# Moving the fourth row block's absolute sums of each adjacency group from the Scalar engine to the Vector engine, with the waits and ordering this needs

A Trainium2 kernel in raw Bass, reviewed for correctness before it was run.

## The reference

~~~python
import numpy as np
import jax
import jax.numpy as jnp
def _softmax(x, axis=-1):
    return jax.nn.softmax(x, axis=axis)
def _gelu(x):
    return jax.nn.gelu(x, approximate=True)
def _silu(x):
    return jax.nn.silu(x)
def _sigmoid(x):
    return jax.nn.sigmoid(x)
def _layernorm(x, axis=-1, eps=1e-05):
    m = jnp.mean(x, axis=axis, keepdims=True)
    v = jnp.var(x, axis=axis, keepdims=True)
    return (x - m) / jnp.sqrt(v + eps)
def _scatter_add(tgt, idx, src, axis=0):
    return tgt.at[idx].add(src)
def _segment_sum(src, seg, n):
    return jax.ops.segment_sum(src, seg, n)
kernel_name = 'mk_adj_preln_d2_adj_r2_b048bf'
def setup_inputs(seed: int=0):
    np.random.seed(seed)
    _w = jnp.asarray
    def _rec_inputs():
        import jax
        import jax.numpy as jnp
        _gk = jax.random.key(seed)
        x = -0.0002928 + 1 * jax.random.normal(jax.random.fold_in(_gk, 1), (2048, 256), jnp.float32)
        _a = jax.random.bernoulli(jax.random.fold_in(_gk, 2), 0.000976562, (2048, 2048))
        _a = jnp.logical_or(_a, jnp.swapaxes(_a, -1, -2))
        _a = jnp.logical_or(_a, jnp.eye(2048, dtype=bool))
        _af = _a.astype(jnp.float32)
        _af = _af * jax.random.uniform(jax.random.fold_in(_gk, 3), (2048, 2048), jnp.float32, 0.05, 0.00012207)
        adj = _af
        return (x, adj)
    x, adj = _rec_inputs()
    def _L0_gnn_setup():
        import jax, jax.numpy as jnp
        import numpy as np
        N = 4096
        INPUT_DIM = 256
        HIDDEN_DIM = 128
        def gcn_layer(adj, x, w):
            return jax.nn.relu(adj @ (x @ w))
        key = jax.random.key(seed)
        ks = jax.random.split(key, 8)
        scale = 0.05
        X = jax.random.normal(ks[0], (N, INPUT_DIM), dtype=jnp.float32)
        adj_ = jax.random.uniform(ks[1], (N, N), dtype=jnp.float32) / N
        dims = [(INPUT_DIM, HIDDEN_DIM), (HIDDEN_DIM, HIDDEN_DIM), (HIDDEN_DIM, HIDDEN_DIM // 2), (HIDDEN_DIM // 2, HIDDEN_DIM), (HIDDEN_DIM, HIDDEN_DIM), (HIDDEN_DIM, INPUT_DIM)]
        Ws = [jax.random.normal(ks[2 + i], d, dtype=jnp.float32) * scale for i, d in enumerate(dims)]
        return {'X': X, 'adj_': adj_, 'W1': Ws[0], 'W2': Ws[1], 'W3': Ws[2], 'W4': Ws[3], 'W5': Ws[4], 'W6': Ws[5]}
    _L0_gnn_all = _L0_gnn_setup()
    _L0_gnn_in = {k: v for k, v in _L0_gnn_all.items() if k in ('W1', 'W2', 'W3', 'W4', 'W5', 'W6')}
    del _L0_gnn_all
    def _L1_gnn_setup():
        import jax, jax.numpy as jnp
        import numpy as np
        N = 4096
        IN_F = 256
        OUT_F = 256
        key = jax.random.key(seed)
        k1, k2, k3 = jax.random.split(key, 3)
        x = jax.random.normal(k1, (N, IN_F), dtype=jnp.float32)
        adj = jax.random.uniform(k2, (N, N), dtype=jnp.float32)
        W = jax.random.normal(k3, (IN_F, OUT_F), dtype=jnp.float32) * 0.1
        return {'x': x, 'adj': adj, 'W': W}
    _L1_gnn_all = _L1_gnn_setup()
    _L1_gnn_in = {k: v for k, v in _L1_gnn_all.items() if k in ('W',)}
    del _L1_gnn_all
    return {'x': x, 'adj': adj, 'L0_gnn_W1': _L0_gnn_in['W1'], 'L0_gnn_W2': _L0_gnn_in['W2'], 'L0_gnn_W3': _L0_gnn_in['W3'], 'L0_gnn_W4': _L0_gnn_in['W4'], 'L0_gnn_W5': _L0_gnn_in['W5'], 'L0_gnn_W6': _L0_gnn_in['W6'], 'L1_gnn_W': _L1_gnn_in['W']}
def reference(x, adj, L0_gnn_W1, L0_gnn_W2, L0_gnn_W3, L0_gnn_W4, L0_gnn_W5, L0_gnn_W6, L1_gnn_W):
    import jax
    import jax.numpy as jnp
    def _L0_gnn_ref(X, adj_, W1, W2, W3, W4, W5, W6):
        import jax, jax.numpy as jnp
        import numpy as np
        N = 4096
        INPUT_DIM = 256
        HIDDEN_DIM = 128
        def gcn_layer(adj, x, w):
            return jax.nn.relu(adj @ (x @ w))
        z = gcn_layer(adj_, X, W1)
        z = gcn_layer(adj_, z, W2)
        z = gcn_layer(adj_, z, W3)
        z = gcn_layer(adj_, z, W4)
        z = gcn_layer(adj_, z, W5)
        z = gcn_layer(adj_, z, W6)
        return z
    def _L1_gnn_ref(x, adj, W):
        import jax, jax.numpy as jnp
        import numpy as np
        N = 4096
        IN_F = 256
        OUT_F = 256
        n = adj.shape[0]
        adj_hat = adj + jnp.eye(n, dtype=adj.dtype)
        degree = adj_hat.sum(axis=1)
        d_inv_sqrt = degree ** (-0.5)
        adj_norm = d_inv_sqrt[:, None] * adj_hat * d_inv_sqrt[None, :]
        return jax.nn.relu(adj_norm @ x @ W)
    h = jnp.maximum(_layernorm(x, axis=-1), 0.0)
    x = x + _L0_gnn_ref(h, adj, L0_gnn_W1, L0_gnn_W2, L0_gnn_W3, L0_gnn_W4, L0_gnn_W5, L0_gnn_W6)
    h = jnp.maximum(_layernorm(x, axis=-1), 0.0)
    x = x + _L1_gnn_ref(h, adj, L1_gnn_W)
    return x
_drawn_inputs = setup_inputs
def setup_inputs(seed=0):
    import zlib
    import numpy as np
    out = dict(_drawn_inputs(seed))
    spreads = {}
    factors = {'L0_gnn_W1': 8.0,
     'L0_gnn_W2': 8.0,
     'L0_gnn_W3': 8.0,
     'L0_gnn_W4': 8.0,
     'L0_gnn_W5': 8.0,
     'L0_gnn_W6': 8.0}
    for name, (base, spread) in spreads.items():
        noise = np.random.default_rng([zlib.crc32(name.encode()), seed]).standard_normal(out[name].shape)
        drawn = base * np.exp(spread * noise) if base else spread * noise
        out[name] = jnp.asarray(drawn.astype(out[name].dtype))
    for name, factor in factors.items():
        out[name] = (out[name] * factor).astype(out[name].dtype)
    return out
~~~

## The kernel before

This version passed the check below.

Parts that the change does not touch are left out, as marked.

~~~python
from contextlib import ExitStack
import concourse.bass as bass
from concourse import mybir
P = 128
F32 = mybir.dt.float32
F16 = mybir.dt.float16
I32 = mybir.dt.int32
ALU = mybir.AluOpType
ACT = mybir.ActivationFunctionType
AX = mybir.AxisListType
RMAX = bass.bass_isa.ReduceOp.max
EXPONENT = 0x7F800000
TINY = 1e-30
TO_HALF = 2.0 ** -14
EPS = 1e-5
def adjacency_net(nc, x, adj, w1, w2, w3, w4, w5, w6, w7, out):
    N, D = x.shape
    NC = N // P
    H = w1.shape[1]
    Q = w3.shape[1]
    IT = 512
    G = N // IT
    CG = IT // P
    LN_BOUND = float(D) ** 0.5
    assert D == 2 * P and H == P and 2 * Q == P and NC == G * CG
    x_v = x.rearrange("(c p) f -> p c f", p=P)
    out_v = out.rearrange("(c p) f -> p c f", p=P)
    with ExitStack() as ctx:
        def sb(name, shape, dt):
            return ctx.enter_context(nc.sbuf_tensor(name, shape, dt))
        def sem(name):
            return ctx.enter_context(nc.semaphore(name))
        at_hi = sb("at_hi", [P, NC, N], F16)
        at_lo = sb("at_lo", [P, NC, N], F16)
        ring = sb("ring", [P, CG, N], F32)
        xs = sb("xs", [P, NC, D], F32)
        z_hi = sb("z_hi", [P, 2, NC, P], F16)
        z_lo = sb("z_lo", [P, 2, NC, P], F16)
        wts = sb("wts", [P, 5 * P + Q], F32)
        w6s = sb("w6s", [P, D], F32)
        w7s = sb("w7s", [P, 2, D], F32)
        zT = sb("zT", [P, IT], F32)
        eye = sb("eye", [P, P], F32)
        eye16 = sb("eye16", [P, P], F16)
        eye2 = sb("eye2", [P, Q], F32)
        ones = sb("ones", [P, P], F32)
        ones16 = sb("ones16", [P, 1], F16)
        stat = sb("stat", [P, CG, 6], F32)
        mv = sb("mv", [P, NC, 2], F32)
        var = sb("var", [P, NC], F32)
        half = sb("half", [P, NC], F32)
        rstd = sb("rstd", [P, NC], F32)
        nbias = sb("nbias", [P, NC], F32)
        rowsum = sb("rowsum", [P, NC], F32)
        rowmax = sb("rowmax", [P, NC], F32)
        t16 = sb("t16", [P, NC], F32)
        ainv = sb("ainv", [P, NC], F32)
        ascale = sb("ascale", [P, NC], F32)
        cnorm = sb("cnorm", [P, 8], F32)
        R = sb("R", [P, 1], F32)
        K = sb("K", [P, 8], F32)
        zmax = sb("zmax", [P, 8], F32)
        gmax = sb("gmax", [P, 8], F32)
        bnd = sb("bnd", [P, 8], F32)
        zinv = sb("zinv", [P, 8], F32)
        zmul = sb("zmul", [P, 8], F32)
        tab = sb("tab", [P, 8, NC], F32)
        dcol = sb("dcol", [P, NC], F32)
        dY = sb("dY", [P, NC], F32)
        dO = sb("dO", [P, NC], F32)
        wmax = sb("wmax", [P, 2], F32)
        wall = sb("wall", [P, 2], F32)
        winv = sb("winv", [P, 2], F32)
        wmul = sb("wmul", [P, 2], F32)
        ginv = sb("ginv", [P, 1], F32)
        gmul = sb("gmul", [P, 1], F32)
# ... lines 77 to 85 left out
        S = ring[:, 0, :]
        S16 = ring[:, 3, :].bitcast(F16).rearrange("p (s n) -> p s n", s=2)
        late = ring[:, 3, :].bitcast(F16)
        w7h = late[:, 0:4 * D].rearrange("p (s h n) -> p s h n", s=2, h=2)
        w6h = late[:, 4 * D:6 * D].rearrange("p (s n) -> p s n", s=2)
        gT = late[:, 6 * D:6 * D + 4 * IT].rearrange("p (h s n) -> p h s n", h=2, s=2)
        gsrc = (ring[:, 1, 0:IT], zT[:, :])
        x6 = ring[:, 0, 0:CG * D].rearrange("p (c f) -> p c f", c=CG)
        pT = ring[:, 1, 0:IT]
        tmp = ring[:, 1, IT:IT + CG * D].rearrange("p (c f) -> p c f", c=CG)
        y1 = ring[:, 2, :].bitcast(F16).rearrange("p (s c f) -> p s c f", s=2, c=NC)
        junk = z_lo[:, 1, :, :].rearrange("p c f -> p (c f)")
        acc = ctx.enter_context(nc.psum_tensor("acc", [P, G * IT], F32))
        work = ctx.enter_context(nc.psum_tensor("work", [P, G, IT], F32))
        work2 = work[:, 0:2, :].rearrange("p b n -> p (b n)").rearrange("p (c f) -> p c f", c=CG)
        last4 = [acc[:, 2 * IT:2 * IT + D], acc[:, 3 * IT:3 * IT + D], work[:, 2, 0:D], work[:, 3, 0:D]]
        x_in = [sem(f"x_in{g}") for g in range(G)]
        row_in = [sem(f"row_in{s}") for s in range(CG)]
        w_in = sem("w_in")
        w_late = sem("w_late")
        consts = sem("consts")
        eyes = sem("eyes")
        absw_done = sem("absw_done")
        norm_mm = sem("norm_mm")
        norm_read = sem("norm_read")
        dve_step = sem("dve_step")
        pool_step = sem("pool_step")
        ln_var = sem("ln_var")
        ln_pow = sem("ln_pow")
        ln_ready = sem("ln_ready")
        h_first = sem("h_first")
        h_done = sem("h_done")
        hT_mm = sem("hT_mm")
        hT_done = sem("hT_done")
        z_mm = sem("z_mm")
        z_act = sem("z_act")
        z_split = sem("z_split")
        abs_done = sem("abs_done")
        max_done = sem("max_done")
        a_scale = sem("a_scale")
        t_mm = sem("t_mm")
        a_hi = sem("a_hi")
        a_lo = sem("a_lo")
        acc_done = sem("acc_done")
        t_ready = sem("t_ready")
        z_scale = sem("z_scale")
        zmax1 = sem("zmax1")
        zmax_done = sem("zmax_done")
        gmax_done = sem("gmax_done")
        mid_mm = sem("mid_mm")
        mid_relu = sem("mid_relu")
        deg_dve = sem("deg_dve")
        deg_pool = sem("deg_pool")
        deg_split = sem("deg_split")
        deg_mm = sem("deg_mm")
        deg_sum = sem("deg_sum")
        deg_pow = sem("deg_pow")
        wmax_done = sem("wmax_done")
        w_split = sem("w_split")
        g_hi = sem("g_hi")
# ... lines 146 to 153 left out
        WDMAS = 6
        WARM = (12, 5, 2)
        block = ctx.enter_context(nc.Block())
        def hT_places(g):
            return (hT[:, CG * g:CG * g + CG, :],
                    acc[:, (g % 2) * 2 * IT:(g % 2 + 1) * 2 * IT].rearrange("p (c n) -> p c n", c=CG))
        @block.sync
        def _(sp):
            def load_x(g):
                sp.dma_start(xs[:, CG * g:CG * g + CG, :], x_v[:, CG * g:CG * g + CG, :]).then_inc(x_in[g], 16)
            load_x(0)
            load_x(1)
            for dst, src in ((W1, w1.rearrange("(h p) n -> p h n", p=P)), (W2, w2), (W3, w3), (W5, w5),
                             (W4[0:Q, :], w4), (W4[Q:P, :], w4)):
                sp.dma_start(dst, src).then_inc(w_in, 16)
            load_x(2)
            load_x(3)
            for s in range(CG):
                sp.dma_start(ring[:, s, :], adj[s * P:(s + 1) * P, :]).then_inc(row_in[s], 16)
            sp.dma_start(w6s[:, :], w6).then_inc(w_late, 16)
            sp.dma_start(w7s[:, :, :], w7.rearrange("(h p) n -> p h n", p=P)).then_inc(w_late, 16)
            for g in range(1, G):
                for s in range(CG):
                    sp.wait_ge(t_mm, g * 16 + (4 * s - 12))
                    sp.wait_ge(abs_done, g * 4 + (s - 3))
                    sp.dma_start(ring[:, s, :], adj[g * IT + s * P:g * IT + (s + 1) * P, :]).then_inc(row_in[s], 16)
            stores = [CG * g for g in range(G)] + [NC - 2, NC - 1, NC]
            for c, d in zip(stores, stores[1:]):
                sp.wait_ge(o_done, d)
                sp.dma_start(out_v[:, c:d, :], xs[:, c:d, :]).then_inc(stored, 16)
            sp.wait_ge(stored, 16 * (len(stores) - 1))
        @block.gpsimd
        def _(pool):
            nc.gpsimd.memset(half[:, :], -0.5).then_inc(consts, 1)
            nc.gpsimd.memset(ones[:, :], 1.0).then_inc(consts, 1)
            nc.gpsimd.memset(eye[:, :], 0.0).then_inc(pool_step, 1)
            pool.wait_ge(pool_step, 1)
            nc.gpsimd.affine_select(out=eye[:, :], in_=eye[:, :], compare_op=ALU.not_equal, fill=1.0, base=0,
                                    pattern=[[-1, P]], channel_multiplier=1).then_inc(consts, 1)
            pool.wait_ge(consts, 3)
            for g in range(G):
                pool.wait_ge(ln_var, g + 1)
                c = slice(CG * g, CG * g + CG)
                nc.gpsimd.tensor_tensor(rstd[:, c], var[:, c], half[:, c], ALU.pow).then_inc(ln_pow, 1)
                pool.wait_ge(ln_pow, g + 1)
                nc.gpsimd.tensor_tensor(nbias[:, c], t16[:, c], rstd[:, c], ALU.mult).then_inc(ln_ready, 1)
            for b in range(NC):
                pool.wait_ge(abs_done, b + 1)
                nc.gpsimd.partition_all_reduce(rowmax[:, b:b + 1], rowsum[:, b:b + 1], P,
                                               RMAX).then_inc(max_done, 1)
            pool.wait_ge(zmax_done, 1)
            nc.gpsimd.partition_all_reduce(gmax[:, 1:2], zmax[:, 1:2], P, RMAX).then_inc(gmax_done, 1)
            pool.wait_ge(a_lo, 4 * NC)
            nc.gpsimd.memset(S[:, 0:N // 2], 0.0).then_inc(deg_pool, 1)
            for l in range(4):
                pool.wait_ge(zmax_done, l + 2)
                nc.gpsimd.partition_all_reduce(gmax[:, l + 2:l + 3], zmax[:, l + 2:l + 3], P,
                                               RMAX).then_inc(gmax_done, 1)
                if l == 0:
                    pool.wait_ge(wmax_done, 1)
                    nc.gpsimd.partition_all_reduce(wall[:, :], wmax[:, :], P, RMAX).then_inc(wmax_done, 1)
                if l == 3:
                    break
                first, count = ((0, 8), (8, 4), (12, 4))[l]
                with pool.Fori(first, first + count) as c:
                    for n, part in enumerate((at_hi, at_lo)):
                        pool.wait_ge(deg_pool, c * 2 + (n + 1))
                        nc.gpsimd.tensor_tensor(S[:, 0:N // 2], S[:, 0:N // 2], part[:, c, 0:N // 2],
                                                ALU.add).then_inc(deg_pool, 1)
            pool.wait_ge(deg_sum, 1)
            nc.gpsimd.tensor_tensor(dcol[:, :], t16[:, :], half[:, :], ALU.pow).then_inc(deg_pow, 1)
            pool.wait_ge(zmax_done, 6)
            nc.gpsimd.partition_all_reduce(gmax[:, 7:8], zmax[:, 7:8], P, RMAX).then_inc(gmax_done, 1)
            with pool.Fori(0, G) as g:
                pool.wait_ge(ln_var, g + (G + 1))
                nc.gpsimd.tensor_tensor(rstd[:, bass.ds(g * CG, CG)], var[:, bass.ds(g * CG, CG)],
                                        half[:, 0:CG], ALU.pow).then_inc(ln_pow, 1)
        @block.scalar
        def _(act):
            act.wait_ge(w_in, 16 * WDMAS)
            nc.scalar.activation(absw, wts[:, :], ACT.Abs).then_inc(absw_done, 1)
            def hi_1(g):
                act.wait_ge(z_scale, 1)
                act.wait_ge(z_mm, g + 1)
                nc.scalar.activation(z_hi[:, 0, CG * g:CG * g + CG, :], work[:, g, :].rearrange(
                    "p (c f) -> p c f", c=CG), ACT.Copy, scale=zmul[:, 1:2]).then_inc(z_act, 1)
            def row_sums(b, s):
                nc.scalar.activation(junk, ring[:, s, :], ACT.Abs,
                                     accum_out=rowsum[:, bass.ds(b, 1)]).then_inc(abs_done, 1)
            def hT_copy(g):
                act.wait_ge(hT_mm, g + 1)
                nc.scalar.activation(*hT_places(g), ACT.Relu).then_inc(hT_done, 1)
            act.wait_ge(ln_ready, 1)
            for k in range(CG):
                last = nc.scalar.activation(h_ln[:, k, :], xs[:, k, :], ACT.Identity, scale=rstd[:, k:k + 1],
                                            bias=nbias[:, k:k + 1])
            last.then_inc(h_first, 1)
            hT_copy(0)
            hT_copy(1)
            act.wait_ge(row_in[0], 16)
            row_sums(0, 0)
            act.wait_ge(row_in[1], 16)
            act.wait_ge(abs_done, 1)
            row_sums(1, 1)
            hT_copy(2)
            hi_1(0)
            hT_copy(3)
            hi_1(1)
            hi_1(2)
            hi_1(3)
            def adjacency_group(g, first=False, last=False):
                for s in range(CG):
                    t = (s + 1) % CG
                    def sums_ahead():
                        act.wait_ge(row_in[t], g * 16 + (16 if t else 32))
                        act.wait_ge(abs_done, g * CG + (s + 1))
                        row_sums(g * CG + (s + 1), t)
                    if not (first and s < 2) and not (last and t == 0):
                        sums_ahead()
                    act.wait_ge(a_scale, g * CG + (s + 1))
                    for q in range(4):
                        act.wait_ge(t_mm, g * 16 + (4 * s + q + 1))
                        nc.scalar.activation(at_hi[:, 4 * q:4 * q + 4, bass.ds(g * IT + s * P, P)],
                                             work[:, q, :].rearrange("p (c f) -> p c f", c=4), ACT.Copy,
                                             scale=ascale[:, bass.ds(g * CG + s, 1)]).then_inc(a_hi, 1)
                    if first and s == 1:
                        sums_ahead()
            adjacency_group(0, first=True)
            with act.Fori(1, G - 1) as g:
                adjacency_group(g)
            adjacency_group(G - 1, last=True)
            def z_bank(l, it, width):
                b = work[:, 0, :] if l == 5 else acc[:, bass.ds(it * IT, CG * width)]
                return b.rearrange("p (c f) -> p c f", c=CG)
            def hi(l, it, width, relu=False):
                act.wait_ge(z_mm, it + (4 * l + 1))
                if relu:
                    act.wait_ge(z_split, it + 4 * l)
                    nc.scalar.activation(tmp[:, :, 0:Q], z_bank(l, it, Q), ACT.Relu, scale=zmul[:, l + 1:l + 2]).then_inc(z_act, 1)
                else:
                    nc.scalar.activation(z_hi[:, l % 2, bass.ds(it * CG, CG), 0:width],
                                         z_bank(l, it, width), ACT.Copy,
                                         scale=zmul[:, l + 1:l + 2]).then_inc(z_act, 1)
            for l in range(1, 6):
                act.wait_ge(z_scale, l + 1)
                with act.Fori(0, G) as it:
                    if l == 4:
                        act.wait_ge(mid_mm, it + 1)
                        nc.scalar.activation(zT[:, :], work[:, it, :], ACT.Relu).then_inc(mid_relu, 1)
                    hi(l, it, Q if l == 2 else P, relu=l == 3)
            def g_high(h):
                nc.scalar.activation(gT[:, h, 0, :], gsrc[h], ACT.Copy).then_inc(g_hi, 1)
            act.wait_ge(deg_split, 2)
            act.wait_ge(w_split, 2)
            with act.Fori(0, G) as it:
                act.wait_ge(t_ready, it + (4 * 5 + 1))
                g_high(0)
                act.wait_ge(z_mm, it + (4 * 6 + 1))
                nc.scalar.activation(x6, work2, ACT.Relu, scale=s6[:, 0:1]).then_inc(x_relu, 1)
                act.wait_ge(ln_ready, it + (G + 1))
                act.wait_ge(z_split, it + 4 * 6)
                for c in range(CG):
                    k = it * CG + c
                    last = nc.scalar.activation(tmp[:, c, :], xs[:, k, :], ACT.Relu, scale=rstd[:, bass.ds(k, 1)],
                                                bias=nbias[:, bass.ds(k, 1)])
                last.then_inc(z_act, 1)
            act.wait_ge(z_split, 4 * 7)
            def result_relu(it):
                for c in range(CG):
                    act.wait_ge(gw_mm, it * CG + (c + 1))
                    nc.scalar.activation(tmp[:, c, :], last4[c], ACT.Relu,
                                         scale=dO[:, bass.ds(it * CG + c, 1)]).then_inc(o_relu, 1)
            for h in range(2):
                act.wait_ge(t_ready, 4 * 6 + h + 1)
# ... lines 328 to 340 left out
        def _(dve):
# ... lines 342 to 359 left out
            nc.vector.tensor_copy(ones16[:, :], ones[:, 0:1]).then_inc(eyes, 1)
            nc.vector.tensor_tensor(eye2[:, :], eye[:, 0:Q], eye[:, Q:P], ALU.add).then_inc(eyes, 1)
            def ln_stats(g):
                dve.wait_ge(x_in[g], 16)
# ... lines 364 to 369 left out
                c = slice(CG * g, CG * g + CG)
                nc.vector.tensor_scalar(t16[:, c], mv[:, c, 0], -1.0, None, ALU.mult)
                nc.vector.tensor_scalar(var[:, c], mv[:, c, 1], EPS, None, ALU.add).then_inc(ln_var, 1)
            def ln_apply(g):
                dve.wait_ge(ln_ready, g + 1)
                for k in range(CG * g, CG * g + CG):
                    last = nc.vector.tensor_scalar(h_ln[:, k, :], xs[:, k, :], rstd[:, k:k + 1], nbias[:, k:k + 1],
                                                   ALU.mult, ALU.add)
                last.then_inc(h_done, 1)
            def lo_1(g):
# ... lines 380 to 388 left out
            dve.wait_ge(norm_mm, 1)
            nc.vector.tensor_reduce(cnorm[:, 4:5], work[:, 2, 0:P], AX.X, ALU.max).then_inc(norm_read, 1)
            ln_apply(1)
            ln_stats(3)
            ln_apply(2)
            ln_apply(3)
            for l, src in ((1, work[:, 3, 0:P]), (2, work[:, 3, P:2 * P]), (3, work[:, 3, 2 * P:2 * P + Q]),
                           (5, work[:, 3, 2 * P + Q:3 * P + Q])):
                last = nc.vector.tensor_reduce(cnorm[:, l:l + 1], src, AX.X, ALU.max)
            step(last)
            step(nc.vector.tensor_scalar(bnd[:, 0:1], cnorm[:, 1:2], LN_BOUND, None, ALU.mult))
            scale_of(1, bnd[:, 0:1])
            nc.vector.tensor_copy(bnd[:, 7:8], bnd[:, 0:1]).then_inc(z_scale, 1)
            def z1_maximum(h):
                nc.vector.tensor_reduce(zmax[:, 0:1] if h == 0 else zmax[:, 7:8],
                                        z_hi[:, 0, h * NC // 2:(h + 1) * NC // 2, :], AX.XY, ALU.max,
                                        apply_absolute_value=True).then_inc(zmax1, 1)
            def z_maximum(l, width):
                nc.vector.tensor_reduce(zmax[:, l:l + 1], z_hi[:, (l - 1) % 2, :, 0:width], AX.XY, ALU.max,
                                        apply_absolute_value=True).then_inc(zmax_done, 1)
            def block_scale(b, i, per, n=1):
                c = bass.ds(b, 1)
                dve.wait_ge(max_done, b + 1)
                loop_step(nc.vector.tensor_scalar(t16[:, c], rowmax[:, c], TINY, TO_HALF, ALU.max, ALU.mult), i, per,
                          2 * n - 1)
                loop_step(nc.vector.tensor_scalar(ainv[:, c].bitcast(I32), t16[:, c].bitcast(I32), EXPONENT, None,
                                                  ALU.bitwise_and), i, per, 2 * n)
                nc.vector.reciprocal(ascale[:, c], ainv[:, c]).then_inc(a_scale, 1)
            def low_halves(b, after=None, then=None):
                dve.wait_ge(a_scale, b + 1)
                for q in range(4):
                    dve.wait_ge(a_hi, b * 4 + (q + 1))
                    at = bass.ds(b * P, P)
                    nc.vector.scalar_tensor_tensor(
                        out=at_lo[:, 4 * q:4 * q + 4, at], in0=work[:, q, :].rearrange("p (c f) -> p c f", c=4),
                        scalar=ascale[:, bass.ds(b, 1)], in1=at_hi[:, 4 * q:4 * q + 4, at], op0=ALU.mult,
                        op1=ALU.subtract).then_inc(a_lo, 1)
                    if q == after:
                        then()
            def off_scales(dst, it, table, relu=False):
                t = table.unsqueeze(2).to_broadcast([P, CG, P])
                src = acc[:, bass.ds(it * IT, IT)].rearrange("p (c n) -> p c n", c=CG)
                d = dst[:, :].rearrange("p (c n) -> p c n", c=CG)
                if relu:
                    return nc.vector.scalar_tensor_tensor(out=d, in0=src, scalar=0.0, in1=t, op0=ALU.max,
                                                          op1=ALU.mult)
                return nc.vector.tensor_tensor(d, src, t, ALU.mult)
            def evacuate(l, it, relu):
                dve.wait_ge(acc_done, it + (4 * (l - 1) + 1))
                table = ainv[:, bass.ds(it * CG, CG)] if l == 1 else tab[:, l, bass.ds(it * CG, CG)]
                off_scales(pT if l == 4 else zT, it, table, relu).then_inc(t_ready, 1)
            def lo(l, it, width):
                dve.wait_ge(z_act, it + (4 * l + 1))
                c = bass.ds(it * CG, CG)
                if width == P:
                    dst = z_lo[:, l % 2, c, :]
                else:
                    dst = z_hi[:, l % 2, c, Q:P]
                src = work[:, 0, :] if l == 5 else acc[:, bass.ds(it * IT, CG * width)]
                nc.vector.scalar_tensor_tensor(
                    out=dst, in0=src.rearrange("p (c f) -> p c f", c=CG),
                    scalar=zmul[:, l + 1:l + 2], in1=z_hi[:, l % 2, c, 0:width], op0=ALU.mult,
                    op1=ALU.subtract).then_inc(z_split, 1)
            def take_scale(l):
                step(nc.vector.tensor_scalar(zinv[:, l:l + 1].bitcast(I32), bnd[:, l:l + 1].bitcast(I32), EXPONENT,
                                             None, ALU.bitwise_and))
                last = nc.vector.reciprocal(zmul[:, l:l + 1], zinv[:, l:l + 1])
                if l == 2:
                    step(last)
                    last = nc.vector.tensor_tensor(zmul[:, 2:3], zmul[:, 2:3], zinv[:, 1:2], ALU.mult)
                last.then_inc(z_scale, 1)
                step(nc.vector.tensor_scalar(tab[:, l, :], ainv[:, :], zinv[:, l:l + 1], None, ALU.mult))
            def next_scale(l):
                step(nc.vector.tensor_tensor(K[:, l + 1:l + 2], K[:, l + 1:l + 2], zinv[:, l:l + 1], ALU.mult))
                dve.wait_ge(gmax_done, l)
                step(nc.vector.tensor_scalar(bnd[:, l + 1:l + 2], gmax[:, l:l + 1], K[:, l + 1:l + 2], TINY * TO_HALF,
                                             ALU.mult, ALU.max))
                take_scale(l + 1)
            def sum_chunk(j, done):
                for n, part in enumerate((at_hi, at_lo)):
                    dve.wait_ge(deg_dve, done + n)
                    nc.vector.tensor_tensor(S[:, N // 2:N], S[:, N // 2:N], part[:, j, N // 2:N],
                                            ALU.add).then_inc(deg_dve, 1)
            def first_bound():
                dve.wait_ge(gmax_done, 1)
                step(nc.vector.tensor_scalar(K[:, 2:3], cnorm[:, 2:3], zinv[:, 1:2], TO_HALF, ALU.mult, ALU.mult))
                step(nc.vector.tensor_scalar(K[:, 2:3], K[:, 2:3], gmax[:, 1:2], None, ALU.mult))
            def bounds():
                dve.wait_ge(max_done, NC)
                step(nc.vector.tensor_reduce(R[:, :], rowmax[:, :], AX.X, ALU.max))
                step(nc.vector.tensor_scalar(bnd[:, 2:3], R[:, 0:1], K[:, 2:3], TINY * TO_HALF, ALU.mult, ALU.max))
                take_scale(2)
                nc.vector.tensor_scalar(K[:, 3:4], cnorm[:, 3:4], R[:, 0:1], TO_HALF, ALU.mult, ALU.mult)
                nc.vector.tensor_scalar(K[:, 4:5], R[:, :], TO_HALF, None, ALU.mult)
                nc.vector.tensor_scalar(K[:, 6:7], R[:, :], TO_HALF, None, ALU.mult)
                step(nc.vector.tensor_scalar(K[:, 5:6], cnorm[:, 5:6], R[:, 0:1], TO_HALF, ALU.mult, ALU.mult))
                step(nc.vector.tensor_scalar(K[:, 5:6], K[:, 5:6], cnorm[:, 4:5], None, ALU.mult))
            lo_1(0)
            lo_1(1)
            block_scale(0, 0, 0)
            z1_maximum(0)
            lo_1(2)
            lo_1(3)
            low_halves(0, 0, lambda: block_scale(1, 0, 0))
            low_halves(1)
            block_scale(2, 0, 0)
            low_halves(2, 2, lambda: block_scale(3, 0, 0))
            low_halves(3, 2, lambda: block_scale(4, 0, 0))
            z1_maximum(1)
            dve.wait_ge(zmax1, 2)
            nc.vector.tensor_tensor(zmax[:, 1:2], zmax[:, 0:1], zmax[:, 7:8], ALU.max).then_inc(zmax_done, 1)
            with dve.Fori(1, G - 1) as g:
                for s in range(CG):
                    low_halves(g * CG + s, 2, lambda: block_scale(g * CG + (s + 1), g - 1, 2 * CG, s + 1))
                    if s == 1:
                        evacuate(1, g - 1, True)
            steps[0] += 2 * CG * (G - 2)
            for b in range(NC - CG, NC - 1):
                low_halves(b, 2, lambda: block_scale(b + 1, 0, 0))
                if b == NC - CG + 1:
                    evacuate(1, G - 2, True)
                    first_bound()
            bounds()
            low_halves(NC - 1)
            with dve.Fori(0, G - 1) as it:
                lo(1, it, P)
            evacuate(1, G - 1, True)
            lo(1, G - 1, P)
            dve.wait_ge(z_split, 4 * 2)
            def split(l, it):
                if l == 3:
                    dve.wait_ge(z_act, it + (4 * l + 1))
                    c = bass.ds(it * CG, CG)
                    loop_step(nc.vector.tensor_copy(z_hi[:, 1, c, 0:Q], tmp[:, :, 0:Q]), it, 1, 1)
                    nc.vector.tensor_tensor(z_hi[:, 1, c, Q:P], tmp[:, :, 0:Q], z_hi[:, 1, c, 0:Q],
                                            ALU.subtract).then_inc(z_split, 1)
                else:
                    lo(l, it, Q if l == 2 else P)
            def degrees():
                dve.wait_ge(deg_mm, NC // 2)
                step(nc.vector.tensor_tensor(t16[:, :], work[:, 3, 0:NC], ainv[:, :], ALU.mult))
                nc.vector.tensor_scalar(t16[:, :], t16[:, :], 1.0, None, ALU.add).then_inc(deg_sum, 1)
            def degree_scale():
                dve.wait_ge(deg_pow, 1)
                nc.vector.tensor_reduce(zmax[:, 7:8], dcol[:, :], AX.X, ALU.max).then_inc(zmax_done, 1)
                dve.wait_ge(gmax_done, 6)
                step(nc.vector.tensor_scalar(bnd[:, 6:7], gmax[:, 7:8], LN_BOUND, None, ALU.mult))
                scale_of(7, bnd[:, 6:7])
                nc.vector.tensor_scalar(dY[:, :], dcol[:, :], zmul[:, 7:8], None, ALU.mult)
                step(nc.vector.tensor_scalar(dO[:, :], dcol[:, :], zinv[:, 7:8], None, ALU.mult))
                step(nc.vector.tensor_scalar(dO[:, :], dO[:, :], ginv[:, :], winv[:, 1:2], ALU.mult, ALU.mult))
            def late_weights():
                dve.wait_ge(wmax_done, 2)
                step(nc.vector.tensor_scalar(winv[:, :], wall[:, :], TINY, TO_HALF, ALU.max, ALU.mult))
                step(nc.vector.tensor_scalar(winv[:, :].bitcast(I32), winv[:, :].bitcast(I32), EXPONENT, None,
                                             ALU.bitwise_and))
                nc.vector.reciprocal(wmul[:, :], winv[:, :])
                step(nc.vector.tensor_scalar(ginv[:, :], R[:, :], 1.0, 2.0, ALU.add, ALU.mult))
                step(nc.vector.tensor_scalar(ginv[:, :].bitcast(I32), ginv[:, :].bitcast(I32), EXPONENT, None,
                                             ALU.bitwise_and))
                nc.vector.reciprocal(gmul[:, :], ginv[:, :])
                step(nc.vector.tensor_scalar(s6[:, :], zinv[:, 6:7], ginv[:, :], winv[:, 0:1], ALU.mult, ALU.mult))
                nc.vector.tensor_scalar(tab[:, 6, :], ainv[:, :], gmul[:, 0:1], None, ALU.mult)
                for w, mul, halves in ((w6s[:, :], wmul[:, 0:1], w6h), (w7s[:, :, :], wmul[:, 1:2], w7h)):
                    step(nc.vector.tensor_scalar(w, w, mul, None, ALU.mult))
                    step(nc.vector.tensor_copy(halves[:, 0], w))
                    nc.vector.tensor_tensor(halves[:, 1], w, halves[:, 0], ALU.subtract).then_inc(w_split, 1)
            for l, first, count in ((2, 1, 3), (3, 10, 1), (4, 13, 1)):
                z_maximum(l, Q if l in (3, 4) else P)
                next_scale(l)
                if l == 2:
                    dve.wait_ge(w_late, 32)
                    nc.vector.tensor_reduce(wmax[:, 0:1], w6s[:, :], AX.X, ALU.max, apply_absolute_value=True)
                    nc.vector.tensor_reduce(wmax[:, 1:2], w7s[:, :, :], AX.XY, ALU.max,
                                            apply_absolute_value=True).then_inc(wmax_done, 1)
                    nc.vector.tensor_tensor(S[:, N // 2:N], at_hi[:, 0, N // 2:N], at_lo[:, 0, N // 2:N],
                                            ALU.add).then_inc(deg_dve, 1)
                with dve.Fori(0, G - 1) as it:
                    evacuate(l, it, relu=l == 2)
# ... lines 568 to 599 left out
            def x1_stats(it):
                c = slice(it * CG, it * CG + CG)
                dve.wait_ge(x_relu, it + 1)
                nc.vector.tensor_tensor(xs[:, c, :], xs[:, c, :], x6, ALU.add).then_inc(x1_done, 1)
                dve.wait_ge(x1_done, it + 1)
                for k in range(CG):
# ... lines 606 to 609 left out
                step(last)
                nc.vector.tensor_scalar(var[:, c], mv[:, c, 1], EPS, None, ALU.add).then_inc(ln_var, 1)
                dve.wait_ge(ln_pow, it + (G + 1))
                step(nc.vector.tensor_tensor(rstd[:, c], rstd[:, c], dY[:, c], ALU.mult))
# ... lines 614 to 630 left out
            def a_plus_i(it, h, per=2, parts=1):
# ... lines 632 to 634 left out
                for q in range(parts):
# ... lines 636 to 641 left out
                    nc.vector.scalar_tensor_tensor(out=dst[:, at], in0=work[:, h, at], scalar=gmul[:, 0:1],
                                                   in1=dst[:, at], op0=ALU.mult, op1=ALU.add).then_inc(t_ready, 1)
            def result(it):
                for c in range(CG):
                    dve.wait_ge(o_relu, it * CG + (c + 1))
                    k = bass.ds(it * CG + c, 1)
                    nc.vector.tensor_tensor(xs[:, k, :], xs[:, k, :], tmp[:, c:c + 1, :], ALU.add).then_inc(o_done, 1)
            with dve.Fori(0, G - 1) as it:
                for h in range(2):
# ... lines 651 to 661 left out
        def _(pe):
# ... lines 663 to 671 left out
            nc.tensor.matmul(work[:, 2, 0:P], ones[0:Q, :], absw[0:Q, 4 * P + Q:5 * P + Q], start=True,
                             stop=True).then_inc(norm_mm, 1)
            def ln_transposes(g):
                if g == 0:
# ... lines 676 to 706 left out
            def transposes(g, s, q):
                if q == 0:
                    pe.wait_ge(row_in[s], g * 16 + 16)
                for k in range(4):
                    n = (4 * q + k) * P
                    last = nc.tensor.transpose(work[:, q, k * P:(k + 1) * P], ring[:, s, n:n + P], eye[:, :])
                last.then_inc(t_mm, 1)
            for s in range(2):
                for q in range(4):
# ... lines 716 to 719 left out
                    transposes(0, s, q)
            def products(l, out_, j, i, first=False, last=False, n=IT):
                if l == 7:
                    zh, zl = z_hi[:, 0, j, :], z_lo[:, 0, j, :]
# ... lines 724 to 732 left out
                return nc.tensor.matmul(out_, zh, a, start=False, stop=last)
            def unit(l, out_, i, slots={}, z_count=None, after=None, js=range(NC)):
                for j in js:
                    if z_count and j % CG == 0:
# ... lines 737 to 746 left out
            def to_nodes(l, it, w, width):
# ... lines 748 to 751 left out
                last.then_inc(z_mm, 1)
            def halves_product(out_, h, c, w, start=True, stop=True):
                hi, lo = gT[:, h, 0, c * P:(c + 1) * P], gT[:, h, 1, c * P:(c + 1) * P]
                nc.tensor.matmul(out_, lo, w[:, 0], start=start, stop=False)
                nc.tensor.matmul(out_, hi, w[:, 1], start=False, stop=False)
                return nc.tensor.matmul(out_, hi, w[:, 0], start=False, stop=stop)
            def small_a(l, it):
# ... lines 759 to 764 left out
                elif l == 4:
                    pe.wait_ge(t_ready, it + (4 * 3 + 1))
                    nc.tensor.matmul(work[:, it, :], W4, pT[:, :], start=True, stop=True).then_inc(mid_mm, 1)
                elif l == 5:
                    pe.wait_ge(t_ready, it + (4 * 4 + 1))
# ... lines 770 to 778 left out
            def small_b(l, it):
                if l == 4:
# ... lines 781 to 784 left out
                    last.then_inc(z_mm, 1)
            def first_layer_unit(g, small=True, last=False):
                for h in range(2):
                    for j in range(NC):
# ... lines 789 to 826 left out
            def y_transposed(it):
# ... lines 828 to 834 left out
                last.then_inc(yt_mm, 1)
            def last_product(it, h, split=True, ready=None):
                if split:
                    pe.wait_ge(g_split, it * 2 + (4 + 1 + h))
# ... lines 839 to 870 left out
_INS = ["x", "adj", "L0_gnn_W1", "L0_gnn_W2", "L0_gnn_W3", "L0_gnn_W4", "L0_gnn_W5", "L0_gnn_W6", "L1_gnn_W"]
def kernel(**inputs):
# ... lines 873 to 878 left out
    for name in _INS:
        a = _np.ascontiguousarray(inputs[name])
        arrays[f"in_{name}"] = a
        args.append(nc.dram_tensor(f"in_{name}", a.shape, _mybir.dt.from_np(a.dtype), kind="ExternalInput").ap())
    out = nc.dram_tensor("out", arrays["in_x"].shape, _mybir.dt.float32, kind="ExternalOutput").ap()
# ... lines 884 to 886 left out
~~~

## The change

The Scalar engine computes the absolute row sums of all sixteen adjacency blocks, and this load sits beside its fp16 conversions. The change gives every fourth block, the one in ring slot 3, to the Vector engine. That engine sums it in four 512-column pieces placed between the low-half steps, then folds the pieces into `rowsum`. A new semaphore `dve_sums` counts five steps per group, `abs_done` now counts three, and the ring refill waits on `max_done`, which covers both kinds of sum. Most block scales are issued earlier, and the first `gmax` reduction moves into the GpSimd block loop so that the bound that needs it is not held up.

~~~diff
--- before.py
+++ after.py
@@ -51,8 +51,9 @@
         half = sb("half", [P, NC], F32)
         rstd = sb("rstd", [P, NC], F32)
         nbias = sb("nbias", [P, NC], F32)
         rowsum = sb("rowsum", [P, NC], F32)
+        sums4 = sb("sums4", [P, 4], F32)
         rowmax = sb("rowmax", [P, NC], F32)
         t16 = sb("t16", [P, NC], F32)
         ainv = sb("ainv", [P, NC], F32)
         ascale = sb("ascale", [P, NC], F32)
@@ -120,8 +121,9 @@
         z_mm = sem("z_mm")
         z_act = sem("z_act")
         z_split = sem("z_split")
         abs_done = sem("abs_done")
+        dve_sums = sem("dve_sums")
         max_done = sem("max_done")
         a_scale = sem("a_scale")
         t_mm = sem("t_mm")
         a_hi = sem("a_hi")
@@ -174,9 +176,9 @@
             sp.dma_start(w7s[:, :, :], w7.rearrange("(h p) n -> p h n", p=P)).then_inc(w_late, 16)
             for g in range(1, G):
                 for s in range(CG):
                     sp.wait_ge(t_mm, g * 16 + (4 * s - 12))
-                    sp.wait_ge(abs_done, g * 4 + (s - 3))
+                    sp.wait_ge(max_done, g * 4 + (s - 3))
                     sp.dma_start(ring[:, s, :], adj[g * IT + s * P:g * IT + (s + 1) * P, :]).then_inc(row_in[s], 16)
             stores = [CG * g for g in range(G)] + [NC - 2, NC - 1, NC]
             for c, d in zip(stores, stores[1:]):
                 sp.wait_ge(o_done, d)
@@ -197,13 +199,17 @@
                 nc.gpsimd.tensor_tensor(rstd[:, c], var[:, c], half[:, c], ALU.pow).then_inc(ln_pow, 1)
                 pool.wait_ge(ln_pow, g + 1)
                 nc.gpsimd.tensor_tensor(nbias[:, c], t16[:, c], rstd[:, c], ALU.mult).then_inc(ln_ready, 1)
             for b in range(NC):
-                pool.wait_ge(abs_done, b + 1)
+                if b % CG == CG - 1:
+                    pool.wait_ge(dve_sums, (b // CG + 1) * 5)
+                else:
+                    pool.wait_ge(abs_done, b // CG * (CG - 1) + b % CG + 1)
                 nc.gpsimd.partition_all_reduce(rowmax[:, b:b + 1], rowsum[:, b:b + 1], P,
                                                RMAX).then_inc(max_done, 1)
-            pool.wait_ge(zmax_done, 1)
-            nc.gpsimd.partition_all_reduce(gmax[:, 1:2], zmax[:, 1:2], P, RMAX).then_inc(gmax_done, 1)
+                if b == CG + 1:
+                    pool.wait_ge(zmax_done, 1)
+                    nc.gpsimd.partition_all_reduce(gmax[:, 1:2], zmax[:, 1:2], P, RMAX).then_inc(gmax_done, 1)
             pool.wait_ge(a_lo, 4 * NC)
             nc.gpsimd.memset(S[:, 0:N // 2], 0.0).then_inc(deg_pool, 1)
             for l in range(4):
                 pool.wait_ge(zmax_done, l + 2)
@@ -265,11 +271,11 @@
                 for s in range(CG):
                     t = (s + 1) % CG
                     def sums_ahead():
                         act.wait_ge(row_in[t], g * 16 + (16 if t else 32))
-                        act.wait_ge(abs_done, g * CG + (s + 1))
+                        act.wait_ge(abs_done, g * (CG - 1) + min(s + 1, CG - 1))
                         row_sums(g * CG + (s + 1), t)
-                    if not (first and s < 2) and not (last and t == 0):
+                    if t < CG - 1 and not (first and s < 2) and not (last and t == 0):
                         sums_ahead()
                     act.wait_ge(a_scale, g * CG + (s + 1))
                     for q in range(4):
                         act.wait_ge(t_mm, g * 16 + (4 * s + q + 1))
@@ -413,19 +419,31 @@
                           2 * n - 1)
                 loop_step(nc.vector.tensor_scalar(ainv[:, c].bitcast(I32), t16[:, c].bitcast(I32), EXPONENT, None,
                                                   ALU.bitwise_and), i, per, 2 * n)
                 nc.vector.reciprocal(ascale[:, c], ainv[:, c]).then_inc(a_scale, 1)
-            def low_halves(b, after=None, then=None):
+            def low_halves(b, hooks={}):
                 dve.wait_ge(a_scale, b + 1)
                 for q in range(4):
                     dve.wait_ge(a_hi, b * 4 + (q + 1))
                     at = bass.ds(b * P, P)
                     nc.vector.scalar_tensor_tensor(
                         out=at_lo[:, 4 * q:4 * q + 4, at], in0=work[:, q, :].rearrange("p (c f) -> p c f", c=4),
                         scalar=ascale[:, bass.ds(b, 1)], in1=at_hi[:, 4 * q:4 * q + 4, at], op0=ALU.mult,
                         op1=ALU.subtract).then_inc(a_lo, 1)
-                    if q == after:
-                        then()
+                    if q in hooks:
+                        hooks[q]()
+            def sum_part(g, k):
+                if k == 0:
+                    dve.wait_ge(row_in[CG - 1], g * 16 + 16)
+                nc.vector.tensor_reduce(sums4[:, k:k + 1], ring[:, CG - 1, k * IT:(k + 1) * IT], AX.X, ALU.add,
+                                        apply_absolute_value=True).then_inc(dve_sums, 1)
+                if k == 3:
+                    dve.wait_ge(dve_sums, g * 5 + 4)
+                    nc.vector.tensor_reduce(rowsum[:, bass.ds(g * CG + (CG - 1), 1)], sums4[:, :], AX.X,
+                                            ALU.add).then_inc(dve_sums, 1)
+            def group_hooks(g, s, scale):
+                return {1: {0: scale, 2: lambda: sum_part(g, 0), 3: lambda: sum_part(g, 1)},
+                        2: {0: lambda: sum_part(g, 2), 1: lambda: sum_part(g, 3), 3: scale}}.get(s, {0: scale})
             def off_scales(dst, it, table, relu=False):
                 t = table.unsqueeze(2).to_broadcast([P, CG, P])
                 src = acc[:, bass.ds(it * IT, IT)].rearrange("p (c n) -> p c n", c=CG)
                 d = dst[:, :].rearrange("p (c n) -> p c n", c=CG)
@@ -488,24 +506,27 @@
             block_scale(0, 0, 0)
             z1_maximum(0)
             lo_1(2)
             lo_1(3)
-            low_halves(0, 0, lambda: block_scale(1, 0, 0))
-            low_halves(1)
+            low_halves(0, {0: lambda: block_scale(1, 0, 0)})
+            low_halves(1, {2: lambda: sum_part(0, 0), 3: lambda: sum_part(0, 1)})
             block_scale(2, 0, 0)
-            low_halves(2, 2, lambda: block_scale(3, 0, 0))
-            low_halves(3, 2, lambda: block_scale(4, 0, 0))
+            sum_part(0, 2)
+            sum_part(0, 3)
+            low_halves(2, {0: lambda: block_scale(3, 0, 0)})
+            low_halves(3, {0: lambda: block_scale(4, 0, 0)})
             z1_maximum(1)
             dve.wait_ge(zmax1, 2)
             nc.vector.tensor_tensor(zmax[:, 1:2], zmax[:, 0:1], zmax[:, 7:8], ALU.max).then_inc(zmax_done, 1)
             with dve.Fori(1, G - 1) as g:
                 for s in range(CG):
-                    low_halves(g * CG + s, 2, lambda: block_scale(g * CG + (s + 1), g - 1, 2 * CG, s + 1))
+                    low_halves(g * CG + s, group_hooks(
+                        g, s, lambda: block_scale(g * CG + (s + 1), g - 1, 2 * CG, s + 1)))
                     if s == 1:
                         evacuate(1, g - 1, True)
             steps[0] += 2 * CG * (G - 2)
             for b in range(NC - CG, NC - 1):
-                low_halves(b, 2, lambda: block_scale(b + 1, 0, 0))
+                low_halves(b, group_hooks(G - 1, b - (NC - CG), lambda: block_scale(b + 1, 0, 0)))
                 if b == NC - CG + 1:
                     evacuate(1, G - 2, True)
                     first_bound()
             bounds()
~~~

## The check

The check is the build for the chip, then a run in the instruction-level simulator with its race detector on. The run must end, and the outputs must be finite and agree with the reference within bounds. The ways it can end:

A. it passes
B. a data race: two accesses to the same memory (SBUF, PSUM or DRAM) that nothing orders, a PSUM bank conflict among them
C. a semaphore race: a wait that different increments can meet, or an increment or clear that is not ordered with a wait and can change what the wait sees
D. deadlock or hang: instructions wait on each other for ever, whether the build finds the cycle, the simulator stops, or the run times out
E. NaN or inf turns up in an output or on the way
F. wrong values: finite, but they differ from the reference by more than the check allows
G. a read of memory that was never written or still holds another tile's data, or an access out of bounds
H. the build refuses the kernel: no space, an operand or instruction that the hardware rules do not allow, or a check of the builder such as low-precision accumulation
I. the chip stops the program with an error

## The review, before the run

Sizes: N=2048, NC=16, G=4, CG=4, IT=512.

**`abs_done` counts.**
- ACT sums blocks 0, 1 and 2 of group 0, then block 4 at s=3. Groups 1 and 2 each sum 4g+1, 4g+2 and 4g+4. The last group sums 13 and 14. The total is 12.
- The guard `g * (CG - 1) + min(s + 1, CG - 1)` gives 3g+1, 3g+2 and 3g+3 at s=0, 1, 3. Each equals the number of sums already issued, so the rewrite of `junk` stays ordered.
- GpSimd waits `b // CG * (CG - 1) + b % CG + 1`: 1, 2, 3, 4, ..., 12 at b=14. All are reachable and each covers its own block.

**`dve_sums` counts.**
- Each group makes four part increments and one final increment. The final reduce waits for `g * 5 + 4`: 4, 9, 14, 19. GpSimd waits for 5, 10, 15, 20.
- Only DVE increments it, in program order.

**`sums4`.** The read after write is closed by that wait. Before the next group rewrites it, DVE passes `block_scale(4g+3)`, which waits `max_done` 4g+4. GpSimd gives that only after `dve_sums` 5(g+1), so the reuse is ordered.

**Ring slots.**
- The refill of slot s for group g waits `max_done >= 4g+s-3`, the reduction of the block being replaced. GpSimd passed `abs_done` or `dve_sums` for that block first, so ACT and DVE reads precede the DMA.
- PE reads are covered by the kept `t_mm` wait.
- DVE waits `row_in[3] >= 16g+16` at k=0. The next DMA into slot 3 cannot start until these sums are reduced, so that count is unambiguous.
- Later reuse of `ring[:, 3, :]` as `late` or `S16` follows `max_done` 16 on DVE, `dve_sums` 20 on GpSimd, and later DVE signals on ACT.

**Deadlock, group 0.**
- `low_halves(1)` runs parts 0 and 1. `block_scale(2)` needs ACT's sum of block 2, issued after block 1's four `a_hi` steps, which DVE does not hold up.
- Parts 2 and 3 precede `low_halves(2)`, whose hook `block_scale(3)` needs `max_done` 4.

**Deadlock, later groups.**
- At s=0, 1 and 3 the scale moves to q=0. ACT issues the sum it needs before block b's `a_hi`, so it does not depend on the remaining quarters.
- At s=2, parts 2 and 3 run at q=0 and 1 and the scale at q=3, so `dve_sums` is complete first.
- `row_in[3]` of group g needs only `t_mm` 16g and `max_done` 4g, both from the previous group.

**The moved `gmax` reduction.** This place deserves the least trust.
- After b=5, GpSimd blocks on `zmax_done` 1. DVE raises that before its Fori. Its last need from GpSimd is `block_scale(4)`, i.e. `max_done` 5, given at b=4. So there is no cycle.
- Left after the loop, the reduction would have deadlocked: `first_bound` waits `gmax_done` 1 after b=13, while b=15 needs sums DVE makes during b=14. The move is needed and correct.

**`dve_step`.** The order of `block_scale`, `first_bound` and `bounds` is unchanged, with still eight loop steps per trip. `sum_part` uses its own semaphore.

**Closures.** The hooks run inside `low_halves` in the same Python iteration, so `s` and `b` hold the intended values.

**PSUM.** The new reduces touch SBUF only. PE's overwrite of `work` is still governed by `a_hi` and `a_lo`, whose increments and order are unchanged.

**Shapes and numerics.**
- Each part reduces [P, 512] fp32 to [P, 1], and the fold reduces [P, 4] to [P, 1]. The sums only choose a power-of-two scale and bounds, so a different addition order is harmless.
- `sums4` costs 16 bytes per partition. The visible tensors total roughly 203 KiB against about 208 KiB usable on the Trainium skill's SBUF page.

**Small doubts.** Loop-variable multiplies by 3 and 5 are new where the visible ones were powers of two. The absolute-value flag is newly paired with `ALU.add`. An `abs_done` wait in unseen lines that still expected 16 would hang.

A 88%, B 3%, C 1%, D 4%, E 0.5%, F 1%, G 0.5%, H 2%, I 0%.
Forecast: A

## The result

The version passed the check.

## An earlier try

An earlier version of this change deadlocked:

~~~text
DeadlockException: Deadlock detected!
simulate(): machine quiescent with 12 timeline(s) still parked — deadlock:
  core 0 I-105: parked on SemWait { wait: SyncWait { sync_type: semaphore, id: 157, ant_name: Some("o_done"), wait_mode: sem_ge_imm, wait_value: Some(4), wait_reg: None }, receive_overhead_ns: 0 }
  core 0 I-1463: parked on SemWait { wait: SyncWait { sync_type: semaphore, id: 139, ant_name: Some("gmax_done"), wait_mode: sem_ge_imm, wait_value: Some(1), wait_reg: None }, receive_overhead_ns: 7 }
  core 0 I-1465: parked on DeviceAcquire { device: Engine { engine: DVE, component: WAIT_STAGE }, role: OTHER, parts: DeviceParts { mask: 65535, mode: 0 } }
  core 0 I-1468: parked on DeviceAcquire { device: Engine { engine: DVE, component: WAIT_STAGE }, role: OTHER, parts: DeviceParts { mask: 65535, mode: 0 } }
  core 0 I-174: parked on SemWait { wait: SyncWait { sync_type: semaphore, id: 128, ant_name: Some("dve_sums"), wait_mode: sem_ge_imm, wait_value: Some(20), wait_reg: None }, receive_overhead_ns: 35 }
  core 0 I-176: parked on DeviceAcquire { device: Engine { engine: Pool, component: WAIT_STAGE }, role: OTHER, parts: DeviceParts { mask: 65535, mode: 0 } }
[cut]
~~~

From that version to this one:

~~~diff
--- before.py
+++ after.py
@@ -200,20 +200,21 @@
                 pool.wait_ge(ln_pow, g + 1)
                 nc.gpsimd.tensor_tensor(nbias[:, c], t16[:, c], rstd[:, c], ALU.mult).then_inc(ln_ready, 1)
             for b in range(NC):
                 if b % CG == CG - 1:
                     pool.wait_ge(dve_sums, (b // CG + 1) * 5)
                 else:
                     pool.wait_ge(abs_done, b // CG * (CG - 1) + b % CG + 1)
                 nc.gpsimd.partition_all_reduce(rowmax[:, b:b + 1], rowsum[:, b:b + 1], P,
                                                RMAX).then_inc(max_done, 1)
-            pool.wait_ge(zmax_done, 1)
-            nc.gpsimd.partition_all_reduce(gmax[:, 1:2], zmax[:, 1:2], P, RMAX).then_inc(gmax_done, 1)
+                if b == CG + 1:
+                    pool.wait_ge(zmax_done, 1)
+                    nc.gpsimd.partition_all_reduce(gmax[:, 1:2], zmax[:, 1:2], P, RMAX).then_inc(gmax_done, 1)
             pool.wait_ge(a_lo, 4 * NC)
             nc.gpsimd.memset(S[:, 0:N // 2], 0.0).then_inc(deg_pool, 1)
             for l in range(4):
                 pool.wait_ge(zmax_done, l + 2)
                 nc.gpsimd.partition_all_reduce(gmax[:, l + 2:l + 3], zmax[:, l + 2:l + 3], P,
                                                RMAX).then_inc(gmax_done, 1)
                 if l == 0:
                     pool.wait_ge(wmax_done, 1)
                     nc.gpsimd.partition_all_reduce(wall[:, :], wmax[:, :], P, RMAX).then_inc(wmax_done, 1)
~~~

## Which parts matter

Each of these was run through the same check:

- the change without its part at lines 201 to 271 (from `pool.wait_ge(abs_done, b + 1)`) of the kernel before: failed with a data race ("RaceCondition: Single-core race (core 0) / WRITE(rowsum) without proper synchronization with prior op READ(rowsum) which is Pool instruction #22, but this WRITE is only synchronized with Pool instructions through #21. / Prior Instruction I-150 :  PL PartitionAllReduce wait:S[abs_done]>=4 out=[dt.float32@rowmax_set+3:[[16, 128], [1, 1]]] in=[dt.float32@rowsum_set+3:[[16, 128], [1, 1]]] isa_opcode=240 verify=True op_name=PartitionAllReduce _channels=128 _reduce_op=ReduceOp.max  update:S[max_done]++1")

## Why

**The `gmax` reduction on GpSimd.** This is the riskiest place, and the earlier try decides it. That try differed only in running the first `gmax` reduction after the loop over `b`.

- In GpSimd's code order, the `b = 15` wait `pool.wait_ge(dve_sums, (b // CG + 1) * 5)`, which is for 20, then came before that reduction.
- In the Vector engine's code order, `first_bound()` runs after `low_halves` for `b = 13`. Its first line is `dve.wait_ge(gmax_done, 1)`. The last two pieces of block 15 are hooks of `low_halves` for `b = 14`, which is later.
- At `first_bound()` the count is therefore 15 from three groups plus two pieces, 17 in all. GpSimd waits for 20 before giving `gmax_done`, and the Vector engine waits for `gmax_done` before raising 18 to 20.

The trace shows both ends parked: `gmax_done` at `wait_value: Some(1)` and `dve_sums` at `wait_value: Some(20)`.

The kernel before did not have this cycle. There the Scalar engine made block 15's sum, and that sum did not stand behind `first_bound()`.

**Where the reduction may stand.** `if b == CG + 1:` puts it after block 5.

- It waits for `zmax_done` 1, which the Vector engine raises after `low_halves(3, {0: lambda: block_scale(4, 0, 0)})`.
- That hook needs `max_done` 5, given at `b = 4`, before the wait.
- After `b = 3` the reduction would hang: the Vector engine would wait for `max_done` 5 while GpSimd waited for `zmax_done`. By this count `b = 4` to `b = 14` close neither cycle. Not run, except `b = 5`.

**One owner for each `rowsum` column.** The run without the part at lines 201 to 271 keeps the Scalar engine's sums of every block and GpSimd's wait on `abs_done`, while the Vector engine still sums slot 3. It failed with a race on `rowsum`. The prior read was the reduction of column 3 under `wait:S[abs_done]>=4`.

The printed text does not name the write. By the code, the write left unordered with that read is the Vector engine's fold. In the full change `if t < CG - 1 and ...` keeps the Scalar engine off slot 3, and the `dve_sums` wait orders GpSimd after the fold.

**Counts.** The Scalar engine sums blocks 0, 1, 2, 4, 5, 6, 8, 9, 10, 12, 13, 14. GpSimd's `b // CG * (CG - 1) + b % CG + 1` gives each its place in that list, 12 for block 14. Each group adds five to `dve_sums`, and GpSimd waits for 5, 10, 15 and 20.

**Scale after sums.** In the middle groups, `2: {0: lambda: sum_part(g, 2), 1: lambda: sum_part(g, 3), 3: scale}` puts the scale of block 4g+3 after its own sum. With the scale at `q = 0`, the Vector engine would wait for `max_done` that needs its own later pieces. Not run.

**Fold.** `dve.wait_ge(dve_sums, g * 5 + 4)` orders the read of `sums4` after its four writes.

**Ring refill.** `sp.wait_ge(max_done, g * 4 + (s - 3))` names the block being replaced. The old `abs_done` form would no longer do so: 4 would now mean block 4. Whether the kept `t_mm` wait would have ordered slot 3 anyway is not settled. The PE waits are partly left out, and this line was not tried alone.

**Not settled.** Nothing shown says whether the change is faster.

## On a chip

The pass leaves timing open: nothing shown measures whether the moved sums gain time, and the Trainium skill's "VectorE: DVE Perf Modes" page gives `tensor_reduce` only the 1× mode. The same page says that program order alone does not make a read after a write on the Vector engine safe on the chip, and that a semaphore between the two removed the stale reads it measured; the code has one before the fold, `dve.wait_ge(dve_sums, g * 5 + 4)`. No chip run is shown.

## The review in hindsight

The forecast was right. The step that decided it was: "Left after the loop, the reduction would have deadlocked: `first_bound` waits `gmax_done` 1 after b=13, while b=15 needs sums DVE makes during b=14." The earlier try failed in just this way, parked on `gmax_done` for 1 and on `dve_sums` for 20. The review also checked the opposite danger, that the new place could stall `block_scale(4)`, and closed it with `max_done` 5.

The counts of `abs_done` and `dve_sums` hold when recounted. The review does not state that each `rowsum` column has one writer; the run with the GpSimd and Scalar parts left out, where column 3 had two, raced.

One small weakness: the later reuse of slot 3 on the Scalar engine was closed with "later DVE signals on ACT", without naming a wait.

## What to carry to other kernels

When work moves from one engine to another, the consumer's in-order queue now waits on the new engine. List everything behind that wait in the consumer's queue and check that the new producer needs none of it before it delivers. Move the writer and the reader's wait together: a consumer left on the old semaphore, with both engines still writing, raced here.
